# A change to a kernel

A Trainium2 kernel in raw Bass. Each change is traced through the code before it is run; then its result is given, and at the end why.

## The inputs

From the reference program:

~~~python
kernel_name = 'mk_sandwich_d2_jaxref_r8_98d689'
~~~

The reference program's inputs, by name, type and shape:

~~~text
L0_attn_batch: float32 [16, 512, 128]
L0_attn_W_qkv: float32 [128, 384]
L0_attn_u_qkv: float32 [384]
L0_attn_sigma_qkv: float32 [1]
L0_attn_W_proj: float32 [128, 128]
L0_attn_u_proj: float32 [128]
L0_attn_sigma_proj: float32 [1]
L0_ffn_W_gate: float32 [128, 8]
L0_ffn_W1: float32 [8, 128, 512]
L0_ffn_b1: float32 [8, 512]
L0_ffn_W2: float32 [8, 512, 128]
L0_ffn_b2: float32 [8, 128]
L1_attn_Wq: float32 [128, 128]
L1_attn_bq: float32 [128]
L1_attn_Wk: float32 [128, 128]
L1_attn_bk: float32 [128]
L1_attn_Wv: float32 [128, 128]
L1_attn_bv: float32 [128]
L1_attn_Wo: float32 [128, 128]
L1_attn_bo: float32 [128]
L1_attn_pos_emb: float32 [1, 8, 125]
L1_ffn_Win: float32 [128, 64]
L1_ffn_bin_: float32 [64]
L1_ffn_W1: float32 [64, 16]
L1_ffn_b1: float32 [64, 16]
L1_ffn_W2: float32 [64, 16]
L1_ffn_b2: float32 [64]
L1_ffn_Wout: float32 [64, 128]
L1_ffn_bout: float32 [128]
~~~

## The kernel

This version passes the check below. Parts that the changes do not touch are left out, as marked.

~~~python
import concourse.bass as bass
from concourse import mybir
from contextlib import ExitStack
F32 = mybir.dt.float32
BF16 = mybir.dt.bfloat16
ALU = mybir.AluOpType
ACT = mybir.ActivationFunctionType
AX = mybir.AxisListType
P = 128
S, N, D = 16, 512, 128
C = N // P
T = S * C
H, HD = 16, 8
SCALE = HD ** -0.5
EPS = 1e-5
E, HID = 8, 512
F = HID // P
PARTS = 6
KS = PARTS * HD
MR = 3
NPOS = S
# ... lines 22 to 24 left out
LOWEST = -3.4028e38
class Ticks:
    def __init__(self, sem, base=0):
        self.sem, self.base, self.n = sem, base, 0
    def __call__(self, instruction, by=1):
        instruction.then_inc(self.sem, by)
# ... lines 31 to 33 left out
def await_(eng, passed, sem, value):
    eng.wait_ge(sem, value)
    eng.sem_inc(passed, 1)
def load_and_prepare(nc, a, t, sem):
# ... lines 38 to 44 left out
    with ExitStack() as ctx:
        def sb(name, shape, dt=F32):
            return ctx.enter_context(nc.sbuf_tensor(name, shape, dt))
        def ps(name):
            return ctx.enter_context(nc.psum_tensor(name, [P, 512], F32))
# ... lines 50 to 87 left out
        with nc.Block() as block:
            @block.sync
            def _(sp):
                for dst, src in norm_loads:
                    sp.dma_start(dst, src).then_inc(s_norm, 16)
                sp.dma_start(x_sb[:, :, 0, :], x_in[0]).then_inc(t.first_x_loaded, 16)
                sp.dma_start(x_sb[:, :, 1, :], x_in[1]).then_inc(t.second_x_loaded, 16)
                for dst, src in attn_loads:
                    sp.dma_start(dst, src).then_inc(s_attn, 16)
# ... lines 97 to 99 left out
            def _(pool):
# ... lines 101 to 103 left out
                done(pool.memset(t.causal[:, :], 0.0))
                done(pool.memset(head_of[:, :], 1.0))
# ... lines 106 to 112 stand in the diff
                                        base=0, pattern=[[-HD, H]], channel_multiplier=1))
                pool.wait_ge(s_pool, done.value())
                done(pool.affine_select(out=head_of[:, :], in_=head_of[:, :], compare_op=ALU.is_ge, fill=0.0,
# ... lines 116 to 122 stand in the diff
                pool.memset(t.v_ext[:, :, :, :, HD:HD + 1], 1.0)
                pool.memset(t.minus_half[:, :], -0.5)
# ... lines 125 to 131 left out
            def _(act):
                for dst, src in ffn_loads:
                    act.dma_start(dst, src).then_inc(s_ffn, 16)
# ... lines 135 to 137 left out
                act.activation(junk[:, 0:D], pb[:, 0:D], ACT.Square, accum_out=norms[:, 1:2]).then_inc(s_act, 1)
            @block.tensor
            def _(pe):
# ... lines 141 to 155 left out
            def _(dve):
# ... lines 157 to 211 left out
                dve.tensor_tensor(t.b_out[:, :], pd[:, 224:225], bout_col[:, :], ALU.add).then_inc(s_vec, 1)
R = S // C
G = 4
XE = 4
GROUPS = C * R
ORDER = [(0, 1), (1, 1), (0, 2), (0, 3), (1, 2), (1, 3)] + [(c, r) for c in (2, 3) for r in range(1, R)]
ROWS_FIRST = 4
# ... lines 219 to 225 stand in the diff
    class m:
        pass
# ... lines 228 to 238 left out
    m.passed = {k: sem("passed2_" + k) for k in ("vector", "scalar", "pool", "sync")}
    passed = m.passed
    m.xn1, m.xn1_t, m.xn1_t2 = sb("xn1", [P, G, D]), sb("xn1_t", [P, N]), sb("xn1_t2", [P, N])
    m.xe, m.hidden, m.total = sb("xe", [P, XE, N]), sb("hidden", [P, 4, N]), sb("total", [P, G, D])
# ... lines 243 to 262 left out
    def p_means(pool):
        pool.memset(minus_mean, -1.0 / D).then_inc(m.s_means, 1)
        pool.memset(plus_mean, 1.0 / D).then_inc(m.s_means, 1)
        pool.memset(m.ones_row[:, :], 1.0).then_inc(m.s_means, 1)
    def pe_columns(pe, e, bank):
        if e == 0:
            pe.wait_ge(t.experts_loaded, 32 * E)
            pe.wait_ge(m.s_means, 3)
            pe.wait_ge(m.s_b1, 16)
        else:
            pe.wait_ge(m.s_biased, e)
        pe.matmul(bank[:, :], minus_mean, t.w1[:, e, :], start=True, stop=False)
        pe.matmul(bank[:, :], plus_mean, b1_row[:, e, :], start=False, stop=True).then_inc(m.s_columns, 1)
    def pe_attention_columns(pe, n, bank):
        weights, biases = ((t.w_at, t.b_at), (t.w_kink, t.b_kink))[n]
        width = (3 * D, 2 * NPOS * H)[n]
        pe.wait_ge(m.s_biased, E + n)
        pe.matmul(bank[:, 0:width], minus_mean, weights[:, :], start=True, stop=False)
        pe.matmul(bank[:, 0:width], plus_mean, biases[0:1, :], start=False, stop=True).then_inc(m.s_columns, 1)
    def v_biased_attention(dve, n, bank):
        weights, width = ((t.w_at, 3 * D), (t.w_kink, 2 * NPOS * H))[n]
        dve.wait_ge(m.s_columns, E + n + 1)
        dve.tensor_tensor(weights[:, :], weights[:, :], bank[:, 0:width], ALU.add).then_inc(m.s_biased, 1)
    def v_biased_weights(dve, e, bank):
        dve.wait_ge(m.s_columns, e + 1)
        dve.tensor_tensor(t.w1[:, e, :], t.w1[:, e, :], bank[:, :], ALU.add).then_inc(m.s_biased, 1)
    def v_row_stats(dve, j):
# ... lines 290 to 294 left out
        for n in range(G):
            ins = dve.bn_aggr(mv_p[:, n, :], stats_p[:, n, :])
        ins.then_inc(m.s_var_p, 1)
    def p_root(pool, mv, r, shift, s_var, s_shift, s_rstd, j):
        await_(pool, passed["pool"], s_var, j + 1)
        pool.tensor_scalar(shift[:, :], mv[:, :, 0], -1.0, None, ALU.mult)
        pool.tensor_scalar(r[:, :], mv[:, :, 1], EPS, None, ALU.add).then_inc(s_shift, 1)
# ... lines 302 to 313 left out
    def a_rows(act, j):
        await_(act, passed["scalar"], m.s_rstd_p, j + 1)
        for n in range(G):
            ins = act.activation(m.xn1[:, n, :], tile(j, n), ACT.Identity, scale=rstd_p[:, n:n + 1], bias=shift_p[:, n:n + 1])
        ins.then_inc(m.s_xnp, 1)
    def pe_turn_rows(pe, j, bank, s_fill):
        pe.wait_ge(m.s_xnp, j + 1)
        for n in range(G):
            mm = pe.transpose(bank[:, n * P:(n + 1) * P], m.xn1[:, n, :], t.ident[:, :])
        mm.then_inc(s_fill, 1)
    def pe_gates(pe, bank, s_fill):
        for n in range(G):
            mm = pe.matmul(bank[:, n * E:(n + 1) * E], m.xn1_t2[:, n * P:(n + 1) * P], t.w_gate[:, :], start=True, stop=True)
# ... lines 327 to 353 left out
    def pe_mask(pe, j, bank, s_fill):
        pe.wait_ge(m.s_mask, j + 1)
        for n in range(G):
            mm = pe.transpose(bank[0:E, n * P:(n + 1) * P], gexp[:, n, :], t.ident[:, :])
        mm.then_inc(s_fill, 1)
    def a_mask(act, bank, s_fill, fill, s_read):
        await_(act, passed["scalar"], s_fill, fill)
# ... lines 361 to 382 left out
    def p_weighted_rows(pool, x):
# ... lines 384 to 389 left out
        if x >= XE:
            await_(pool, passed["pool"], m.s_h, F * (x - XE + 1))
        pool.tensor_tensor(m.xe[:, x % XE, :], m.xn1_t[:, :], m.mask_all[:, e, :], ALU.mult).then_inc(m.s_xe, 1)
    def pe_hidden(pe, q, bank, freed):
# ... lines 394 to 400 left out
        pe.matmul(bank[:, :], t.w1[:, x % E, f * P:(f + 1) * P], m.xe[:, x % XE, :], start=True, stop=True).then_inc(m.s_h, 1)
    def a_relu(act, q, bank):
# ... lines 403 to 405 left out
        act.activation(m.hidden[:, q % 4, :], bank[:, :], ACT.Relu).then_inc(m.s_relu, 1)
    def pe_expert(pe, q, bank):
# ... lines 408 to 415 left out
        for n in range(G):
            mm = pe.matmul(bank[:, n * P:(n + 1) * P], m.hidden[:, q % 4, n * P:(n + 1) * P], t.w2[:, k, :],
                           start=False, stop=(k == E * F - 1), skip_group_check=True)
        mm.then_inc(m.s_y, 1)
    def a_total(act, j, bank):
        if j > 0:
            await_(act, passed["scalar"], m.s_x1, j)
        await_(act, passed["scalar"], m.s_y, E * F * (j + 1))
        act.activation(m.total[:, :, :], bank[:, :].rearrange("p (g d) -> p g d", g=G), ACT.Copy).then_inc(m.s_total, 1)
    def v_sum_stats(dve, j):
# ... lines 426 to 431 left out
        for n in range(G):
            ins = dve.bn_aggr(mv_e[:, n, :], stats_e[:, n, :])
        ins.then_inc(m.s_var_e, 1)
    def a_sum_scale(act, j):
        await_(act, passed["scalar"], m.s_total, j + 1)
        await_(act, passed["scalar"], m.s_rstd_e, j + 1)
        for n in range(G):
            ins = act.activation(m.total[:, n, :], m.total[:, n, :], ACT.Identity, scale=rstd_e[:, n:n + 1], bias=shift_e[:, n:n + 1])
        ins.then_inc(m.s_y1, 1)
    def v_sum_add(dve, j):
        dve.wait_ge(m.s_y1, j + 1)
        dve.tensor_tensor(block(j), block(j), m.total[:, :, :], ALU.add).then_inc(m.s_x1, 1)
    m.pe_attention_columns, m.v_biased_attention = pe_attention_columns, v_biased_attention
    m.d_biases, m.p_means, m.pe_columns, m.v_biased_weights = d_biases, p_means, pe_columns, v_biased_weights
    m.v_row_stats, m.p_row_root, m.a_rows, m.pe_turn_rows = v_row_stats, p_row_root, a_rows, pe_turn_rows
# ... lines 447 to 449 left out
    m.a_total, m.v_sum_stats, m.p_sum_root, m.a_sum_scale, m.v_sum_add = a_total, v_sum_stats, p_sum_root, a_sum_scale, v_sum_add
    return m
# ... lines 452 to 464 stand in the diff
    x_t = t.x[:, :, :].rearrange("p (c s) d -> p c s d", s=S)
    s_scores, s_tile_max = sem("scores_for_maxima"), sem("tile_maxima")
# ... lines 467 to 469 left out
    s_st, s_exp, s_masked = sem("scores_turned"), sem("exp_done"), sem("diagonal_masked")
    s_av, s_v, s_vext = sem("values_product"), sem("values_projected"), sem("values_placed")
# ... lines 472 to 480 left out
    passed = {k: sem("passed_" + k) for k in ("tensor", "vector", "scalar", "pool", "sync")}
# ... lines 482 to 498 left out
    def fill_no(b, name):
        return before_fills.index(name) if b < 0 else first_fill[b] + fills_of(b).index(name)
    with ExitStack() as ctx:
        def sb(name, shape, dt=F32):
            return ctx.enter_context(nc.sbuf_tensor(name, shape, dt))
        s_bank = ctx.enter_context(nc.psum_tensor("scores", [P, 2, 512], F32))
        st_bank = ctx.enter_context(nc.psum_tensor("turned", [P, 2, 512], F32))
        o_bank = ctx.enter_context(nc.psum_tensor("o_bank", [P, 512], F32))
        misc = ctx.enter_context(nc.psum_tensor("misc", [P, 512], F32))
        h_bank = ctx.enter_context(nc.psum_tensor("hidden_bank", [P, 512], F32))
        y_bank = m.y_bank
        mx, mres = sb("maxima", [P, 2, 2, 2, NQ]), sb("max_rest", [P, 2, 2 * NQ])
        mparts = sb("max_parts", [P, 2, MR, 2 * NQ], BF16)
        mrows = sb("max_rows", [4 * MR * NQ, 2, P], BF16)
        probs = sb("probs", [P, 4, TRI])
        outs, attn = sb("outs", [P, N]), sb("attn", [P, NQ, D])
        attn_t, rden = sb("attn_t", [P, N]), sb("rden", [P, NQ, 4])
        rest, xn = attn_t, attn_t[:, :].rearrange("p (c d) -> p c d", d=D)
        xn_t, y = sb("xn_t", [P, N]), m.xn1
        stats, mv, rstd = sb("stats", [P, NQ, 6]), sb("mv", [P, NQ, 2]), sb("rstd", [P, NQ])
# ... lines 519 to 565 stand in the diff
            pe.wait_ge(s_o_copied, 4 * b + w + 2)
            pe_fill_wait(pe, fill)
            for qt in range(NQ):
                mm = pe.transpose(misc[:, qt * P:(qt + 1) * P], outs[:, qt * P:(qt + 1) * P], t.ident[:, :])
            mm.then_inc(s_misc, 1)
        def pe_project_in(pe, b, piece, fill):
            pe_fill_wait(pe, fill)
            if piece == 0:
                pe.wait_ge(s_xn, b + 1)
                for c in range(NQ):
                    mm = pe.transpose(misc[:, c * P:(c + 1) * P], xn[:, c, :], t.ident[:, :])
            else:
                mm = pe.matmul(misc[:, :], t.w_qkv[:, (piece - 1) * D:piece * D], xn_t[:, :], start=True, stop=True)
            mm.then_inc(s_misc, 1)
        def pe_project_values(pe, next_fill):
            pe_fill_wait(pe, next_fill)
            for c in range(NQ):
                mm = pe.matmul(misc[:, c * P:(c + 1) * P], xn_t[:, c * P:(c + 1) * P], t.w_qkv[:, 2 * D:3 * D],
                               start=True, stop=True)
            mm.then_inc(s_v, 1)
        def pe_project_out(pe, piece, fill):
            pe_fill_wait(pe, fill)
            for c in range(NQ):
                tile = misc[:, c * P:(c + 1) * P]
                if piece == 0:
                    mm = pe.transpose(tile, attn[:, c, :], t.ident[:, :])
                else:
                    mm = pe.matmul(tile, attn_t[:, c * P:(c + 1) * P], t.w_proj[:, :], start=True, stop=True)
            mm.then_inc(s_misc, 1)
# ... lines 595 to 654 stand in the diff
            own(dve.reciprocal(rden[:, :, :], tb[:, :, :, HD]))
            dve.wait_ge(s_vec, own.value())
            out = attn[:, :, 32 * w:32 * w + 32].rearrange("p q (g d) -> p q g d", d=HD)
            dve.tensor_tensor(out, tb[:, :, :, 0:HD], rden[:, :, :].unsqueeze(3).broadcast_to([P, NQ, 4, HD]),
                              ALU.mult).then_inc(s_misc_read, 1)
        def v_stats(dve, own, rows, st, m, which):
            for c in range(NQ):
                own(dve.bn_stats(st[:, c, :], rows(c)))
            await_(dve, passed["vector"], s_vec, own.value())
            for c in range(NQ):
                ins = dve.bn_aggr(m[:, c, :], st[:, c, :])
            ins.then_inc(s_var[which], 1)
        def v_norm_in(dve, b):
# ... lines 668 to 670 left out
            for c in range(NQ):
                ins = dve.tensor_scalar(xn[:, c, :], x_t[:, c, b, :], mv[:, c, 0:1], rstd[:, c:c + 1],
                                        ALU.subtract, ALU.mult)
            ins.then_inc(s_xn, 1)
        def v_first_part(dve, own, b, k, fill):
            dve.wait_ge(s_misc, fill + 1)
# ... lines 677 to 683 left out
        def v_out_stats(dve, own, fill):
            dve.wait_ge(s_misc_read, fill + 2)
            v_stats(dve, own, lambda c: y[:, c, :], stats2, mv2, "out")
        def v_out_add(dve, own, b):
            dve.wait_ge(s_rstd["out"], b + 1)
            for c in range(NQ):
                ins = dve.tensor_scalar(y[:, c, :], y[:, c, :], mv2[:, c, 0:1], rstd2[:, c:c + 1],
                                        ALU.subtract, ALU.mult)
            own(ins)
            dve.wait_ge(s_vec, own.value())
            dve.tensor_tensor(x_t[:, :, b, :], x_t[:, :, b, :], y[:, :, :], ALU.add).then_inc(s_row_done, 1)
# ... lines 695 to 728 stand in the diff
                        m.v_sum_stats(dve, item // (E * F) - 1)
                    if item is not None and item >= E * F and item % (E * F) == 3:
                        m.v_sum_add(dve, item // (E * F) - 1)
        def a_copy_max(act, b, w, fill):
            if not (isinstance(b, int) and 4 * b + w < 2):
                act.wait_ge(s_mrow[w % 2], 64 * b + 32 * (w // 2))
# ... lines 735 to 748 stand in the diff
            await_(act, passed["scalar"], s_av, 16 * b + 4 * w + 8)
            act.activation(outs[:, :], o_bank[:, :], ACT.Copy).then_inc(s_o_copied, 1)
        def a_copy_misc(act, dst, fill):
            await_(act, passed["scalar"], s_misc, fill + 1)
            act.activation(dst, misc[:, :], ACT.Copy).then_inc(s_misc_read, 1)
        def a_place_values(act, b, par):
            if not (isinstance(b, int) and b < 2):
                act.wait_ge(s_av, 16 * b - 12)
            await_(act, passed["scalar"], s_v, b + 1)
            act.activation(t.v_ext[:, par, :, :, 0:HD], misc[:, :].rearrange("p (c h d) -> p c h d", c=NQ, d=HD), ACT.Copy)\
               .then_inc(s_vext, 1)
        def a_copy_projection(act, b, fill):
            if not (isinstance(b, int) and b == 0):
                act.wait_ge(s_row_done, b)
            a_copy_misc(act, y[:, :, :].rearrange("p c d -> p (c d)"), fill)
        def turned_before(b, w, first):
            if w >= 2:
                return fill_no(b, f"turn{w - 2}")
            if w == 1:
                return None if first else fill_no(b, "turn3")
            return fill_no(b - 1, "turn2")
# ... lines 770 to 800 stand in the diff
                    item = item_at(b, w, s)
                    if item is not None and item >= E * F and item % (E * F) == 0:
                        m.a_total(act, item // (E * F) - 1, y_bank)
                    if item is not None and item >= E * F and item % (E * F) == 2:
                        m.a_sum_scale(act, item // (E * F) - 1)
                    if item is not None and item % (E * F) == 28:
# ... lines 807 to 831 stand in the diff
            await_(pool, passed["pool"], s_split, 3 * quad + 2)
            pool.tensor_copy(mparts[:, :, 1, :], mres[:, :, :]).then_inc(s_split, 1)
            await_(pool, passed["pool"], s_split, 3 * quad + 3)
            pool.tensor_tensor(mparts[:, :, 2, :], mres[:, :, :], mparts[:, :, 1, :], ALU.subtract).then_inc(s_mparts, 1)
        def p_rstd(pool, m, r, which, b):
            await_(pool, passed["pool"], s_var[which], b + 1)
            pool.tensor_scalar(r[:, :], m[:, :, 1], EPS, None, ALU.add).then_inc(s_shifted[which], 1)
            await_(pool, passed["pool"], s_shifted[which], b + 1)
            pool.tensor_tensor(r[:, :], r[:, :], t.minus_half[:, :], ALU.pow).then_inc(s_rstd[which], 1)
        def p_parts(pool, b, k, fill):
            await_(pool, passed["pool"], s_misc_read, fill + 2)
            pool.tensor_copy(parts[k][:, 1, :], rest[:, :]).then_inc(s_rest[k], 1)
            await_(pool, passed["pool"], s_rest[k], b + 1)
            pool.tensor_tensor(parts[k][:, 2, :], rest[:, :], parts[k][:, 1, :], ALU.subtract).then_inc(s_parts[k], 1)
# ... lines 846 to 868 stand in the diff
                        m.p_sum_root(pool, item // (E * F) - 1)
                    if item is not None and item % F == 2 and item < EARLY_ITEMS:
                        m.p_weighted_rows(pool, item // F + 1)
        def d_max_rows(sp, par, w, fill):
            await_(sp, passed["sync"], s_misc_read, fill + 2)
            for e in range(2):
                lo = 64 * e + KS
                sp.dma_start(t.q_stack[lo:lo + MR, par, 2 * w:2 * w + 2, :], mrows[2 * MR * NQ * e:2 * MR * NQ * (e + 1), w % 2, :])\
# ... lines 877 to 881 left out
        def d_load(sp, b, par):
# ... lines 883 to 889 stand in the diff
                    sp.dma_start(stack[64 * e:64 * e + KS, par, :, :], src[e]).then_inc(s_stack, 16)
        def d_row(sp, b, par, first=False, late=False, last=False):
            late = late or last
            if not last:
                d_load(sp, b + 1, 1 - par)
            for w in range(1, QUADS):
                d_max_rows(sp, par, w, fill_no(b, f"max{w}"))
# ... lines 897 to 919 left out
        with nc.Block() as block:
            @block.tensor
            def _(pe):
                pe.sem_inc(s_av, 4)
                for piece in range(3):
                    pe_project_in(pe, 0, piece, fill_no(-1, f"row0_in{piece}"))
                pe_project_values(pe, fill_no(-1, "in0"))
# ... lines 927 to 938 stand in the diff
                pe_project_out(pe, 0, fill_no(S - 1, "last_out0"))
                pe_tail_items(pe, 4, 6)
                pe_project_out(pe, 1, fill_no(S - 1, "last_out1"))
# ... lines 942 to 944 left out
            def _(dve):
# ... lines 946 to 953 left out
                v_stats(dve, own, lambda c: x_t[:, c, 1, :], stats, mv, "in")
# ... lines 955 to 962 stand in the diff
                v_out_stats(dve, own, fill_no(S - 1, "last_out1"))
                v_out_add(dve, own, S - 1)
            @block.scalar
            def _(act):
                act.sem_inc(s_exp, 2)
# ... lines 968 to 980 left out
            def _(pool):
# ... lines 982 to 995 left out
            def _(sp):
# ... lines 997 to 1009 left out
class Step:
    def __init__(self, first_item=None, items=0, summed=None, keys=None, gates=None, attend=None, finish=None):
        self.first_item, self.items, self.summed, self.keys = first_item, items, summed, keys
        self.gates, self.attend, self.finish = gates, attend, finish
# ... lines 1014 to 1023 left out
    def product_at(self, k):
        n = self.index_at(k)
        if n is None and self.items:
            last = k - (32 if self.items == 24 else self.items)
# ... lines 1028 to 1033 left out
    gates = {0: 9, 1: 10, 3: 11, 4: 12, 5: 13, 7: 14, 8: 15}
# ... lines 1035 to 1040 left out
def experts_and_mixing(nc, a, t, m, sem, out):
# ... lines 1042 to 1058 left out
    passed = {k: sem("passed1_" + k) for k in ("vector", "scalar", "pool", "sync")}
# ... lines 1060 to 1066 left out
    with ExitStack() as ctx:
        def sb(name, shape, dt=F32):
            return ctx.enter_context(nc.sbuf_tensor(name, shape, dt))
        banks = [ctx.enter_context(nc.psum_tensor(f"rest_bank{i}", [P, 512], F32)) for i in range(7)]
        h_bank, m1, k_bank, y2_bank, m2, w_bank = banks[0:2], banks[2], banks[3], banks[4], banks[5], banks[6]
# ... lines 1072 to 1385 left out
        def a_step(act, step, before):
# ... lines 1387 to 1442 left out
            if attend:
                await_(act, passed["scalar"], s_shifted, i + 1)
                act.activation(acc[:, :, :, :], acc[:, :, :, :], ACT.Exp).then_inc(s_p, 1)
            if finish:
                a_scale2(act, i, 3, lambda j: m2[:, j * P:(j + 1) * P], y2).then_inc(s_m2_read, 1)
        def p_rstd(pool, mv, r, nm, s_var, s_pool, s_rstd, number):
            await_(pool, passed["pool"], s_var, number)
            pool.tensor_scalar(nm[:, :], mv[:, :, 0], -1.0, None, ALU.mult)
            pool.tensor_scalar(r[:, :], mv[:, :, 1], EPS, None, ALU.add).then_inc(s_pool, 1)
# ... lines 1452 to 1497 left out
        with nc.Block() as block:
            @block.tensor
            def _(pe):
# ... lines 1501 to 1504 left out
            def _(dve):
# ... lines 1506 to 1508 left out
            def _(act):
# ... lines 1510 to 1514 left out
            def _(pool):
# ... lines 1516 to 1518 left out
            def _(sp):
# ... lines 1520 to 1522 left out
def build(nc, a, out):
    with ExitStack() as ctx:
        class t:
            pass
        def sb(name, shape, dt=F32):
            return ctx.enter_context(nc.sbuf_tensor(name, shape, dt))
        def sem(name):
# ... lines 1530 to 1537 stand in the diff
        t.w_in, t.s_in, t.b_in = sb("w_in", [P, P]), sb("s_in", [P, K2]), sb("b_in", [P, K2])
        t.w_out, t.b_out = sb("w_out", [P, K2, D]), sb("b_out", [P, 1])
        t.minus_half = sb("minus_half", [P, C])
# ... lines 1541 to 1552 stand in the diff
            causal_attention(nc, a, t, m, sem)
        experts_and_mixing(nc, a, t, m, sem, out)
_INS = [
    'L0_attn_batch', 'L0_attn_W_qkv', 'L0_attn_u_qkv', 'L0_attn_sigma_qkv',
    'L0_attn_W_proj', 'L0_attn_u_proj', 'L0_attn_sigma_proj', 'L0_ffn_W_gate',
    'L0_ffn_W1', 'L0_ffn_b1', 'L0_ffn_W2', 'L0_ffn_b2',
# ... lines 1559 to 1580 left out
~~~

## The check

Each version is built for the chip and then run in the instruction-level simulator with its race detector on. The run must end, and the outputs must be finite and agree with the reference within bounds. A version can fail by a data race, a semaphore race, a deadlock, NaN or inf, wrong values, a read of memory that it has not written, or a refusal by the build. The simulator fills memory that was never written with NaN and refuses most reads of bytes that still belong to an earlier tile. The race detector takes semaphore waits and drains, with what follows from them, as order. Queue order serves between TensorE's matmuls and transposes, except in the row-tile case below; on another engine it does not order a compute instruction's write after an earlier compute instruction's read, whatever the distance. It also counts as data races, when nothing orders them, two engines on one PSUM bank and 32-partition quadrant, reads included; two matmuls from different row tiles of one tiling mode into one bank and quadrant; and two Pool instructions in which different Q7 cores both read or both write the same 16 partitions, the cores being counted from each operand's start partition. A wait on an engine's compute instruction covers its earlier compute instructions. Most reads of SBUF or PSUM bytes last written under another tensor's name are refused, padding included.

## Change 1, to the kernel above

~~~diff
--- before.py
+++ after.py
@@ -106,7 +106,7 @@
                 pool.wait_ge(s_pool, done.value())
                 done(pool.affine_select(out=t.ident[:, :], in_=t.ident[:, :], compare_op=ALU.not_equal, fill=1.0,
                                         base=0, pattern=[[-1, P]], channel_multiplier=1))
-                last = t.causal[:, :]
+                last = t.causal[:, N - P:N]
                 done(pool.affine_select(out=last, in_=last, compare_op=ALU.is_ge, fill=NEG,
                                         base=0, pattern=[[-1, P]], channel_multiplier=1))
                 done(pool.affine_select(out=head_of[:, :], in_=head_of[:, :], compare_op=ALU.is_ge, fill=0.0,
@@ -116,7 +116,6 @@
                                         base=HD - 1, pattern=[[HD, H]], channel_multiplier=-1))
                 assert done.n == 8
                 done(pool.tensor_copy(t.ident16[:, :], t.ident[:, :]))
-                pool.tensor_copy(t.causal16[:, :], last)
                 done(pool.memset(t.k_stack[:, :, :, :], -1.0))
                 done(pool.memset(t.v_ext[:, :, :, :, :], 0.0))
                 pool.wait_ge(s_pool, done.value())
@@ -219,7 +218,8 @@
 EARLY = 6
 EARLY_ITEMS = 4 * E * EARLY + 20
 TAIL_ITEMS = 12
-FIRST_ITEM_STEP = 32 * 2 + 24
+FIRST_ITEM_QUAD = 4 * 2 + 3
+ITEM_UNITS = (0, 1, 2, 3)
 GATES_IN_ROW = {2: 0, 3: 1, 5: 2, 7: 3, 9: 4, 11: 5, 13: 6}
 HIGH_AFTER = {(2, 3): 0, (4, 3): 1, (6, 3): 2, (8, 3): 3, (10, 3): 4, (12, 3): 5, (14, 3): 6}
 def experts(nc, a, t, sem, sb, bank):
@@ -452,13 +452,15 @@
 NQ = 4
 PAIRS = H // 2
 QUADS = PAIRS // 2
-STEPS = 2 * NQ
-AHEAD = 14
-KEYS_AT = [0, 512, 896, 1152]
+UNITS = 5
+PIECES = [[(0, 0, 0)], [(0, 1, 0)], [(1, 0, 0), (3, 0, 384)], [(1, 1, 0), (3, 1, 384)], [(2, 0, 0), (2, 1, 256)]]
+KEYS_AT = [0, 512, 1024, 896]
 TRI = 1280
+VALUES_ORDER = [0, 1, 3, 2]
+MASKS_BEFORE = [2, 5, 7, 6]
 def item_at(b, w, s):
-    g = STEPS * (QUADS * b + w) + s - FIRST_ITEM_STEP
-    return g // 2 if g >= 0 and g % 2 == 0 else None
+    quad = QUADS * b + w - FIRST_ITEM_QUAD
+    return len(ITEM_UNITS) * quad + ITEM_UNITS.index(s) if quad >= 0 and s in ITEM_UNITS else None
 def causal_attention(nc, a, t, m, sem):
     scratch = {k: nc.dram_tensor("stack_" + k, [H, PARTS, HD, N], BF16, kind="Internal").ap() for k in "qk"}
     part_of = {"q": [0, 0, 0, 1, 1, 2], "k": [0, 1, 2, 0, 1, 0]}
@@ -519,47 +521,48 @@
         stats2, mv2, rstd2 = sb("stats2", [P, NQ, 6]), sb("mv2", [P, NQ, 2]), sb("rstd2", [P, NQ])
         parts = {k: sb("parts_" + k, [P, MR, N], BF16) for k in "qk"}
         turned_max = misc[0:4 * MR * NQ, 0:P // 2].bitcast(BF16)
-        def ahead(b, w, s, by):
-            g = STEPS * w + s + by
-            return b + g // (STEPS * QUADS), g // STEPS % QUADS, g % STEPS
+        def later(b, w):
+            return (b, w + 2) if w < 2 else (b + 1, w - 2)
         def pe_fill_wait(pe, number):
             pe.wait_ge(s_misc_read, number + 1)
         def pe_scores(pe, b, par, w, s):
-            qt, p = NQ - 1 - s // 2, s % 2
-            width, u = (qt + 1) * P, 2 * w + p
             if w == 0 and s == 0:
                 pe.wait_ge(s_stack, 64 * b + 64)
-            if 32 * b + 8 * w + s > 0:
-                pe.wait_ge(s_tile_max, 32 * b + 8 * w + s)
-            for e in range(2):
-                pe.matmul(s_bank[:, e, 0:width], t.q_stack[64 * e:64 * e + KS, par, u, qt * P:(qt + 1) * P],
-                          t.k_stack[64 * e:64 * e + KS, par, u, 0:width], start=True, stop=False, skip_group_check=True)
-            for e in range(2):
-                mm = pe.matmul(s_bank[:, e, width - P:width], t.ident16[:, :], t.causal16[:, :],
-                               start=False, stop=True, skip_group_check=True)
+            if 20 * b + 5 * w + s > 0:
+                pe.wait_ge(s_tile_max, 20 * b + 5 * w + s)
+            for kt, p, at in PIECES[s]:
+                qt, u = NQ - 1 - kt, 2 * w + p
+                width = (qt + 1) * P
+                for e in range(2):
+                    mm = pe.matmul(s_bank[:, e, at:at + width], t.q_stack[64 * e:64 * e + KS, par, u, qt * P:(qt + 1) * P],
+                                   t.k_stack[64 * e:64 * e + KS, par, u, 0:width], start=True, stop=True)
             mm.then_inc(s_scores, 1)
         def pe_turn_max(pe, b, w, fill):
             await_(pe, passed["tensor"], s_mparts, 4 * b + w + 1)
             await_(pe, passed["tensor"], s_misc_read, fill + 1)
             pe.transpose(turned_max, mparts[:, :, :, :].rearrange("p e r q -> p (e r q)"), t.ident16[:, :]).then_inc(s_misc, 1)
         def pe_scores_turned(pe, b, par, w, s):
-            kt, p = s // 2, s % 2
-            u = 2 * w + p
             if s == 0:
                 pe.wait_ge(s_mrow[w % 2], 64 * b + 32 * (w // 2) + 32)
-            for e in range(2):
-                pe.wait_ge(s_exp, 64 * b + 16 * w + 2 * s + e + 1)
-                pe.matmul(st_bank[:, e, 0:N - kt * P], t.k_stack[64 * e:64 * e + KS + MR, par, u, kt * P:(kt + 1) * P],
-                          t.q_stack[64 * e:64 * e + KS + MR, par, u, kt * P:N], start=True, stop=True).then_inc(s_st, 1)
+            last_piece = len(PIECES[s]) - 1
+            for n, (kt, p, at) in enumerate(PIECES[s]):
+                u, width = 2 * w + p, N - kt * P
+                for e in range(2):
+                    if n == 0:
+                        pe.wait_ge(s_exp, 40 * b + 10 * w + 2 * s + e + 1)
+                    mm = pe.matmul(st_bank[:, e, at:at + width], t.k_stack[64 * e:64 * e + KS + MR, par, u, kt * P:(kt + 1) * P],
+                                   t.q_stack[64 * e:64 * e + KS + MR, par, u, kt * P:N], start=True, stop=True)
+                    if n == last_piece:
+                        mm.then_inc(s_st, 1)
         def pe_values(pe, b, par, w, kt):
             if kt == 0:
                 if w == 0:
                     pe.wait_ge(s_vext, b + 1)
                 pe.wait_ge(s_o_copied, 4 * b + w + 1)
-            pe.wait_ge(s_masked, 32 * b + 8 * w + 2 * kt + 2)
+            pe.wait_ge(s_masked, 28 * b + 7 * w + MASKS_BEFORE[kt])
             for g in range(4):
                 mm = pe.matmul(o_bank[32 * g:32 * g + 32, kt * P:N], t.v_ext[:, par, kt, 4 * w + g, :],
-                               probs[:, g, KEYS_AT[kt]:KEYS_AT[kt] + N - kt * P], start=(kt == 0), stop=(kt == NQ - 1),
+                               probs[:, g, KEYS_AT[kt]:KEYS_AT[kt] + N - kt * P], start=(kt == 0), stop=(kt == VALUES_ORDER[-1]),
                                skip_group_check=True)
             mm.then_inc(s_av, 1)
         def pe_turn_outputs(pe, b, w, fill):
@@ -595,60 +598,68 @@
         def pe_row(pe, b, par, first=False, late=False, last=False):
             late, gates = late or last, GATES_IN_ROW.get(b)
             for w in range(QUADS):
-                for s in range(STEPS):
+                for s in range(UNITS):
                     pe_scores_turned(pe, b, par, w, s)
-                    bb, ww, ss = ahead(b, w, s, AHEAD)
-                    if not (last and STEPS * w + s + AHEAD >= STEPS * QUADS):
-                        pe_scores(pe, bb, par if STEPS * w + s + AHEAD < STEPS * QUADS else 1 - par, ww, ss)
-                    if s in (3, 5, 7):
-                        pe_values(pe, b, par, w, (s - 3) // 2)
-                    if s == 1 and w > 0:
-                        pe_values(pe, b, par, w - 1, 3)
-                    if s == 1 and w == 0 and not first:
-                        pe_values(pe, b - 1, 1 - par, QUADS - 1, 3)
-                    if w == 0 and s == 3 and not last:
+                    if not (last and w >= 2):
+                        bb, ww = later(b, w)
+                        pe_scores(pe, bb, par if bb == b else 1 - par, ww, s)
+                    if s == 0 and w > 0:
+                        pe_values(pe, b, par, w - 1, 2)
+                    if s == 0 and w == 0 and not first:
+                        pe_values(pe, b - 1, 1 - par, QUADS - 1, 2)
+                    if s == 2:
+                        pe_values(pe, b, par, w, 0)
+                    if s == 4:
+                        pe_values(pe, b, par, w, 1)
+                        pe_values(pe, b, par, w, 3)
+                    if w == 0 and s == 1 and not last:
                         pe_project_values(pe, fill_no(b, "max1"))
-                    if w == 0 and s == 5 and not last:
+                    if w == 0 and s == 2 and not last:
                         pe.wait_ge(s_vext, b + 2)
-                    if s == 5 and w < 3:
+                    if s == 2 and w < 3:
                         pe_turn_max(pe, b, w + 1, fill_no(b, f"max{w + 1}"))
-                    if s == 5 and w == 3 and not last:
+                    if s == 2 and w == 3 and not last:
                         pe_turn_max(pe, b + 1, 0, fill_no(b, "max0"))
-                    if s == 6 and w > 0:
+                    if s == 3 and w > 0:
                         pe_turn_outputs(pe, b, w - 1, fill_no(b, f"turn{w - 1}"))
-                    if s == 6 and w == 0 and not first:
+                    if s == 3 and w == 0 and not first:
                         pe_turn_outputs(pe, b - 1, 3, fill_no(b, "turn3"))
-                    if w == 1 and s in (1, 3) and not first:
-                        pe_project_out(pe, s // 2, fill_no(b, f"out{s // 2}"))
-                    if w == 2 and s in (1, 3) and not late:
-                        pe_project_in(pe, b + 2, s // 2, fill_no(b, f"in{s // 2}"))
-                    if w == 3 and s == 1 and not late:
+                    if w == 2 and s in (0, 1) and not late:
+                        pe_project_in(pe, b + 2, s, fill_no(b, f"in{s}"))
+                    if w == 3 and s == 0 and not late:
                         pe_project_in(pe, b + 2, 2, fill_no(b, "in2"))
-                    if gates is not None and w == 0 and s == 7:
+                    if gates is not None and w == 0 and s == 4:
                         pe_fill_wait(pe, fill_no(b, "rows_turned"))
                         m.pe_turn_rows(pe, gates, misc, s_misc)
                     if gates is not None and w == 1 and s == 0:
                         pe_fill_wait(pe, fill_no(b, "gates"))
                         m.pe_gates(pe, misc, s_misc)
-                    if gates is not None and w == 1 and s == 7:
+                    if gates is not None and w == 1 and s == 4:
                         pe_fill_wait(pe, fill_no(b, "mask"))
                         m.pe_mask(pe, gates, misc, s_misc)
-                    if b == 1 and s in (0, 4):
-                        m.pe_columns(pe, 2 * w + s // 4, h_bank)
-                    if b == 2 and w == 0 and s in (0, 4):
-                        m.pe_attention_columns(pe, s // 4, h_bank)
+                    if b == 1 and s in (0, 3):
+                        m.pe_columns(pe, 2 * w + s // 3, h_bank)
+                    if b == 2 and w == 0 and s in (0, 3):
+                        m.pe_attention_columns(pe, s // 3, h_bank)
                     item = item_at(b, w, s)
                     if item is not None and 0 < item <= EARLY_ITEMS:
                         m.pe_expert(pe, item - 1, y_bank)
                     if item is not None and item < EARLY_ITEMS:
                         m.pe_hidden(pe, item, h_bank, item)
+                    if w == 1 and s in (0, 1) and not first:
+                        pe_project_out(pe, s, fill_no(b, f"out{s}"))
         def v_maxima(dve, b, w, s):
-            qt, p = NQ - 1 - s // 2, s % 2
             if s == 0 and not (isinstance(b, int) and 4 * b + w < 2):
                 dve.wait_ge(s_mparts, 4 * b + w - 1)
-            dve.wait_ge(s_scores, 32 * b + 8 * w + s + 1)
-            dve.tensor_reduce(mx[:, w % 2, :, p, qt], s_bank[:, :, 0:(qt + 1) * P], AX.X, ALU.max)\
-               .then_inc(s_tile_max, 1)
+            dve.wait_ge(s_scores, 20 * b + 5 * w + s + 1)
+            for kt, p, at in PIECES[s]:
+                qt = NQ - 1 - kt
+                width = (qt + 1) * P
+                for e in range(2):
+                    scores = s_bank[:, e, at:at + width]
+                    ins = dve.tensor_tensor_reduce(scores, scores, t.causal[:, N - width:N], 1.0, LOWEST, ALU.add, ALU.max,
+                                                   mx[:, w % 2, e, p, qt:qt + 1])
+            ins.then_inc(s_tile_max, 1)
         def v_norm_outputs(dve, own, w, fill):
             dve.wait_ge(s_misc, fill + 1)
             tb = misc[:, :].rearrange("p (q g r) -> p q g r", q=NQ, g=4)
@@ -695,34 +706,34 @@
         def v_row(dve, b, own, first=False, late=False, last=False):
             late, gates = late or last, GATES_IN_ROW.get(b)
             for w in range(QUADS):
-                for s in range(STEPS):
-                    if not (last and STEPS * w + s + AHEAD >= STEPS * QUADS):
-                        v_maxima(dve, *ahead(b, w, s, AHEAD))
-                    if s == 7 and (w > 0 or not first):
+                for s in range(UNITS):
+                    if not (last and w >= 2):
+                        v_maxima(dve, *later(b, w), s)
+                    if s == 3 and (w > 0 or not first):
                         v_norm_outputs(dve, own, (w - 1) % QUADS, fill_no(b, f"turn{(w - 1) % QUADS}"))
-                    if first and w == 1 and s == 2:
+                    if first and w == 1 and s == 1:
                         dve.wait_ge(t.rest_x_loaded, 16 * (S - 2))
-                    if w == 1 and s == 2 and not late:
+                    if w == 1 and s == 1 and not late:
                         v_stats(dve, own, lambda c, b=b: x_t[:, c, b + 2, :], stats, mv, "in")
-                    if w == 1 and s == 5 and not first:
+                    if w == 1 and s == 2 and not first:
                         v_out_stats(dve, own, fill_no(b, "out1"))
-                    if w == 1 and s == 7 and not late:
+                    if w == 1 and s == 4 and not late:
                         v_norm_in(dve, b + 2)
                     if w == 2 and s == 0 and not first:
                         v_out_add(dve, own, b - 1)
-                    if w == 2 and s == 4 and not late:
+                    if w == 2 and s == 1 and not late:
                         v_first_part(dve, own, b + 2, "q", fill_no(b, "in1"))
-                    if w == 3 and s == 2 and not late:
+                    if w == 3 and s == 0 and not late:
                         v_first_part(dve, own, b + 2, "k", fill_no(b, "in2"))
-                    if b == 1 and s in (1, 5):
+                    if b == 1 and s in (1, 4):
                         m.v_biased_weights(dve, 2 * w + s // 4, h_bank)
-                    if b == 2 and w == 0 and s in (1, 5):
+                    if b == 2 and w == 0 and s in (1, 4):
                         m.v_biased_attention(dve, s // 4, h_bank)
-                    if gates is not None and w == 0 and s == 2:
+                    if gates is not None and w == 0 and s == 1:
                         m.v_row_stats(dve, gates)
                     if gates is not None and w == 1 and s == 0:
                         m.v_gates(dve, gates, misc, s_misc, fill_no(b, "gates") + 1, s_misc_read)
-                    if gates is not None and w == 1 and s == 4:
+                    if gates is not None and w == 1 and s == 3:
                         m.v_mask(dve, gates)
                     item = item_at(b, w, s)
                     if item is not None and item >= E * F and item % (E * F) == 1:
@@ -735,14 +746,19 @@
             await_(act, passed["scalar"], s_misc, fill + 1)
             act.activation(mrows[:, w % 2, :], turned_max, ACT.Copy).then_inc(s_misc_read, 1)
         def a_exp(act, b, w, s):
-            kt, p = s // 2, s % 2
-            width = N - kt * P
-            if p == 0:
-                act.wait_ge(s_av, 16 * b + 4 * w + kt + 1)
+            first_kt, p = PIECES[s][0][:2]
+            if s != 1 and s != 3:
+                act.wait_ge(s_av, 16 * b + 4 * w + (1, None, 3, None, 4)[s])
             for e in range(2):
-                await_(act, passed["scalar"], s_st, 64 * b + 16 * w + 2 * s + e + 1)
-                act.activation(probs[:, 2 * p + e, KEYS_AT[kt]:KEYS_AT[kt] + width], st_bank[:, e, 0:width], ACT.Exp,
-                               scale=SCALE).then_inc(s_exp, 1)
+                await_(act, passed["scalar"], s_st, 40 * b + 10 * w + 2 * s + e + 1)
+                if s < 4:
+                    at = KEYS_AT[first_kt]
+                    dst, src = probs[:, 2 * p + e, at:at + N], st_bank[:, e, :]
+                else:
+                    at = KEYS_AT[2]
+                    dst = probs[:, :, :].rearrange("p (a e) k -> p a e k", e=2)[:, :, e, at:at + 2 * P]
+                    src = st_bank[:, e, :].rearrange("p (a k) -> p a k", a=2)
+                act.activation(dst, src, ACT.Exp, scale=SCALE).then_inc(s_exp, 1)
         def a_copy_outputs(act, b, w, turned=None):
             if turned is not None:
                 act.wait_ge(s_misc, turned + 1)
@@ -770,31 +786,31 @@
         def a_row(act, b, par, first=False, late=False, last=False):
             late, gates = late or last, GATES_IN_ROW.get(b)
             for w in range(QUADS):
-                for s in range(STEPS):
-                    a_exp(act, b, w, s)
-                    if w == 0 and s == 3 and not last:
-                        a_place_values(act, b + 1, 1 - par)
-                    if s == 2 and w > 0:
-                        a_copy_outputs(act, b, w - 1, turned_before(b, w, first))
-                    if s == 2 and w == 0 and not first:
-                        a_copy_outputs(act, b - 1, 3, turned_before(b, w, first))
-                    if s == 5 and w < 3:
-                        a_copy_max(act, b, w + 1, fill_no(b, f"max{w + 1}"))
-                    if s == 5 and w == 3 and not last:
-                        a_copy_max(act, b + 1, 0, fill_no(b, "max0"))
+                for s in range(UNITS):
                     if w == 1 and s == 1 and not first:
                         a_copy_misc(act, attn_t[:, :], fill_no(b, "out0"))
-                    if w == 1 and s == 3 and not first:
+                    if w == 1 and s == 2 and not first:
                         a_copy_projection(act, b - 1, fill_no(b, "out1"))
-                    if w == 2 and s == 1 and not late:
+                    a_exp(act, b, w, s)
+                    if s == 1 and w > 0:
+                        a_copy_outputs(act, b, w - 1, turned_before(b, w, first))
+                    if s == 1 and w == 0 and not first:
+                        a_copy_outputs(act, b - 1, 3, turned_before(b, w, first))
+                    if w == 0 and s == 1 and not last:
+                        a_place_values(act, b + 1, 1 - par)
+                    if s == 2 and w < 3:
+                        a_copy_max(act, b, w + 1, fill_no(b, f"max{w + 1}"))
+                    if s == 2 and w == 3 and not last:
+                        a_copy_max(act, b + 1, 0, fill_no(b, "max0"))
+                    if w == 2 and s == 0 and not late:
                         a_copy_misc(act, xn_t[:, :], fill_no(b, "in0"))
+                    if gates is not None and w == 0 and s == 3:
+                        m.a_rows(act, gates)
                     if gates is not None and w == 0 and s == 4:
-                        m.a_rows(act, gates)
-                    if gates is not None and w == 0 and s == 7:
                         a_copy_misc(act, m.xn1_t2[:, :], fill_no(b, "rows_turned"))
-                    if gates is not None and w == 1 and s == 2:
+                    if gates is not None and w == 1 and s == 1:
                         m.a_gate_exp(act, gates)
-                    if gates is not None and w == 1 and s == 7:
+                    if gates is not None and w == 1 and s == 4:
                         m.a_mask(act, misc, s_misc, fill_no(b, "mask") + 1, s_misc_read)
                     if gates == 0 and w == 2 and s == 0:
                         m.a_expert_rows(act, 0)
@@ -807,25 +823,24 @@
                         m.a_expert_rows(act, item // (E * F) + 1)
                     if item is not None and item < EARLY_ITEMS:
                         m.a_relu(act, item, h_bank)
-                    if first:
-                        k = STEPS * w + s
-                        if k % 4 == 2:
-                            u = k // 4
-                            act.dma_start(t.w1[:, u, :], a["L0_ffn_W1"][u]).then_inc(t.experts_loaded, 16)
-                            act.dma_start(t.w2[:, F * u:F * u + F, :], a["L0_ffn_W2"][u].rearrange("(f p) d -> p f d", p=P))\
-                               .then_inc(t.experts_loaded, 16)
+                    if first and s in (1, 3):
+                        u = 2 * w + s // 3
+                        act.dma_start(t.w1[:, u, :], a["L0_ffn_W1"][u]).then_inc(t.experts_loaded, 16)
+                        act.dma_start(t.w2[:, F * u:F * u + F, :], a["L0_ffn_W2"][u].rearrange("(f p) d -> p f d", p=P))\
+                           .then_inc(t.experts_loaded, 16)
         def p_mask(pool, b, w, s):
-            kt, p = s // 2, s % 2
-            await_(pool, passed["pool"], s_exp, 64 * b + 16 * w + 2 * s + 4)
-            diagonal = probs[:, 2 * p:2 * p + 2, KEYS_AT[kt]:KEYS_AT[kt] + P]
-            pool.affine_select(out=diagonal, in_=diagonal, compare_op=ALU.is_ge, fill=0.0, base=0,
-                               pattern=[[0, 2], [1, P]], channel_multiplier=-1).then_inc(s_masked, 1)
+            await_(pool, passed["pool"], s_exp, 40 * b + 10 * w + 2 * s + 4)
+            for kt, p, _ in PIECES[s] if s < 4 else PIECES[s][:1]:
+                heads = slice(2 * p, 2 * p + 2) if s < 4 else slice(0, 4)
+                diagonals = probs[:, heads, KEYS_AT[kt]:KEYS_AT[kt] + P]
+                pool.affine_select(out=diagonals, in_=diagonals, compare_op=ALU.is_ge, fill=0.0, base=0,
+                                   pattern=[[0, heads.stop - heads.start], [1, P]], channel_multiplier=-1).then_inc(s_masked, 1)
         def p_split_maxima(pool, b, w, turned):
             maxima = mx[:, w % 2, :, :, :].rearrange("p e a q -> p e (a q)")
             quad = 4 * b + w
             if turned is not None:
                 await_(pool, passed["pool"], s_misc, turned + 1)
-            await_(pool, passed["pool"], s_tile_max, 8 * quad + 8)
+            await_(pool, passed["pool"], s_tile_max, 5 * quad + 5)
             pool.tensor_copy(mparts[:, :, 0, :], maxima).then_inc(s_split, 1)
             await_(pool, passed["pool"], s_split, 3 * quad + 1)
             pool.tensor_tensor(mres[:, :, :], maxima, mparts[:, :, 0, :], ALU.subtract).then_inc(s_split, 1)
@@ -846,23 +861,23 @@
         def p_row(pool, b, first=False, late=False, last=False):
             late, gates = late or last, GATES_IN_ROW.get(b)
             for w in range(QUADS):
-                for s in range(STEPS):
+                for s in range(UNITS):
                     p_mask(pool, b, w, s)
-                    if s == 2 and w < 3:
+                    if s == 1 and w < 3:
                         p_split_maxima(pool, b, w + 1, fill_no(b - 1, "max0") if w == 0 else fill_no(b, f"max{w}"))
-                    if s == 2 and w == 3 and not last:
+                    if s == 1 and w == 3 and not last:
                         p_split_maxima(pool, b + 1, 0, fill_no(b, "max3"))
-                    if w == 1 and s == 3 and not late:
+                    if w == 1 and s == 2 and not late:
                         p_rstd(pool, mv, rstd, "in", b + 2)
-                    if w == 1 and s == 6 and not first:
+                    if w == 1 and s == 3 and not first:
                         p_rstd(pool, mv2, rstd2, "out", b - 1)
-                    if w == 2 and s == 5 and not late:
+                    if w == 2 and s == 2 and not late:
                         p_parts(pool, b + 2, "q", fill_no(b, "in1"))
-                    if w == 3 and s == 3 and not late:
+                    if w == 3 and s == 1 and not late:
                         p_parts(pool, b + 2, "k", fill_no(b, "in2"))
-                    if gates is not None and w == 0 and s == 3:
+                    if gates is not None and w == 0 and s == 2:
                         m.p_row_root(pool, gates)
-                    if gates == 0 and w == 2 and s == 6:
+                    if gates == 0 and w == 2 and s == 4:
                         m.p_weighted_rows(pool, 0)
                     item = item_at(b, w, s)
                     if item is not None and item >= E * F and item % (E * F) == 1:
@@ -883,7 +898,7 @@
             await_(sp, passed["sync"], s_written["q"], 96 * b + 96)
             await_(sp, passed["sync"], s_written["k"], 96 * b + 96)
             if not (isinstance(b, int) and b < 2):
-                await_(sp, passed["sync"], s_st, 64 * b - 64)
+                await_(sp, passed["sync"], s_st, 40 * b - 40)
             for k, stack in (("q", t.q_stack), ("k", t.k_stack)):
                 src = scratch[k].rearrange("(u e) r d n -> e (r d) u n", e=2)
                 for e in range(2):
@@ -927,12 +942,12 @@
                 pe.wait_ge(s_vext, 1)
                 for piece in range(3):
                     pe_project_in(pe, 1, piece, fill_no(-1, f"in{piece}"))
-                for g in range(AHEAD):
-                    pe_scores(pe, 0, 0, g // STEPS, g % STEPS)
-                    if g == 11:
+                for g in range(2 * UNITS):
+                    pe_scores(pe, 0, 0, g // UNITS, g % UNITS)
+                    if g == 7:
                         pe_turn_max(pe, 0, 0, fill_no(-1, "max0"))
                 all_rows(pe, pe_row)
-                pe_values(pe, S - 1, 1, QUADS - 1, 3)
+                pe_values(pe, S - 1, 1, QUADS - 1, 2)
                 pe_tail_items(pe, 0, 2)
                 pe_turn_outputs(pe, S - 1, 3, fill_no(S - 1, "last_turn3"))
                 pe_tail_items(pe, 2, 4)
@@ -955,8 +970,8 @@
                 v_norm_in(dve, 1)
                 v_first_part(dve, own, 1, "q", fill_no(-1, "in1"))
                 v_first_part(dve, own, 1, "k", fill_no(-1, "in2"))
-                for g in range(AHEAD):
-                    v_maxima(dve, 0, g // STEPS, g % STEPS)
+                for g in range(2 * UNITS):
+                    v_maxima(dve, 0, g // UNITS, g % UNITS)
                 for b in range(S):
                     v_row(dve, b, own, first=(b == 0), late=(b == S - 2), last=(b == S - 1))
                 v_norm_outputs(dve, own, 3, fill_no(S - 1, "last_turn3"))
@@ -1530,8 +1545,7 @@
             return ctx.enter_context(nc.semaphore(name))
         t.x = sb("x", [P, T, D])
         t.ident, t.ident16 = sb("ident", [P, P]), sb("ident16", [P, P], BF16)
-        t.w_at, t.b_at = sb("w_at", [P, 3 * D]), sb("b_at", [P, 3 * D])
-        t.w_kink, t.b_kink = sb("w_kink", [P, 2 * NPOS * H]), sb("b_kink", [P, 2 * NPOS * H])
+        t.w_at, t.w_kink = sb("w_at", [P, 3 * D]), sb("w_kink", [P, 2 * NPOS * H])
         t.w_o, t.b_o = sb("w_o", [P, D]), sb("b_o", [P, D])
         t.w_gate, t.w1, t.w2 = sb("w_gate", [P, E]), sb("w1", [P, E, HID]), sb("w2", [P, E * F, D])
         t.b2 = sb("b2", [E, D])
@@ -1541,12 +1555,13 @@
         t.first_x_loaded, t.second_x_loaded, t.rest_x_loaded = sem("first_x_loaded"), sem("second_x_loaded"), sem("rest_x_loaded")
         t.experts_loaded = sem("expert_weights_loaded")
         m = experts(nc, a, t, sem, sb, ctx.enter_context(nc.psum_tensor("experts_bank", [P, 512], F32)))
+        t.b_at, t.b_kink = m.hidden[:, 0, 0:3 * D], m.hidden[:, 1, 0:2 * NPOS * H]
         with ExitStack() as first:
             def sb0(name, shape, dt=F32):
                 return first.enter_context(nc.sbuf_tensor(name, shape, dt))
             t.w_qkv, t.w_proj = sb0("w_qkv", [P, 3 * D]), sb0("w_proj", [P, D])
             t.ones = sb0("ones", [P, P])
-            t.causal, t.causal16 = sb0("causal", [P, P]), sb0("causal16", [P, P], BF16)
+            t.causal = sb0("causal", [P, N])
             t.q_stack, t.k_stack = sb0("q_stack", [P, 2, PAIRS, N], BF16), sb0("k_stack", [P, 2, PAIRS, N], BF16)
             t.v_ext = sb0("v_ext", [P, 2, NQ, H, 32])
             load_and_prepare(nc, a, t, sem)
~~~

### Trace

1. Hunks in order.
- Setup: the `causal` triangle moves to the last 128 of 512 columns, and `causal16` goes.
- Constants: items indexed by quad; `UNITS`, `PIECES`, `KEYS_AT`, `VALUES_ORDER`, `MASKS_BEFORE`.
- PE: scores (`s_bank`, `s_tile_max`, `s_scores`), turned scores (`st_bank`, `s_exp`, `s_st`), values (`o_bank`, `s_masked`, `s_av`), order of `misc` fills.
- DVE: `tensor_tensor_reduce` in place on `s_bank`, row schedule.
- ACT: `a_exp` into `probs`, schedule, expert loads.
- Pool: `p_mask`, `s_tile_max` target, schedule.
- SP: `s_st` target.
- Prologue of 10 units, tail value 2.
- `b_at`, `b_kink` become views of `m.hidden`.

2. Setup. `memset(t.causal[:, :], 0.0)` covers all 512 columns. The select on columns 384:512 follows `pool.wait_ge(s_pool, done.value())` and puts NEG where j > i. The number of `done` calls before `assert done.n == 8` is unchanged, since the removed copy was not counted. DVE now reads `causal`, in a later Block than the one that wrote it. `minus_half` and the ones of `v_ext` cross the same Block boundary. Space falls: causal +1536, causal16 −256, biases −1536−2048 bytes.

3. Score pieces. With kt=1 the width is 384 at 0, and kt=3 has 128 at 384. With kt=2 there are two of 256, at 0 and 256. Each fills 512 columns of one bank. Does a second `start=True` destroy the first piece? The Trainium skill's PSUM page says that it clears bits, not data, and neither piece accumulates later. Bank e is written only from row tile 64e, so different row tiles never meet in a bank.

4. Score semaphores. Unit n=20b+5w+s waits `s_tile_max` ≥ n, so every earlier unit has been reduced. DVE waits `s_scores` ≥ n+1, and there is one increment per unit on the last matmul. At n=0 no wait is needed; at n=319 the wait is 319. The reduce has one PSUM input (`scores`) and one SBUF input (`causal`), with an fp32 PSUM output, which VectorE may do. `causal[:, N - width:N]` puts the triangle on the diagonal block. `mx` columns are distinct per (e, p, qt): 16 per quad, all written by five units. The guard `s_mparts` ≥ 4b+w−1 means that quad Q−2 has been split. Pool waits 5·quad+5, which is all of that quad.

5. Turned scores and exp. `act.sem_inc(s_exp, 2)` gives a base of 2. After unit (Q,s,e) the count is 10Q+2s+e+3. PE waits 10Q+2s+e+1, which is the previous unit's read of bank e. `s_st` gains two per unit, on the last piece for e=0 and then e=1; ACT waits 10Q+2s+e+1. Where a unit has two pieces, the first matmul of bank e precedes the incrementing one in PE order. The waits match at Q=0 (1 and 2 against the base 2) and at Q=63.

6. `probs` layout. s=2 writes columns 512:1024, which puts kt=1 at 512 and kt=3 at 896. s=4 writes 1024:1280 for both p through the `(a e)` view, and 2p+e matches. `TRI` is 1280.

7. Masks. Increments per quad are 1,1,2,2,1, which is 7. kt0 needs 2; kt1 (p1) is the fifth, kt3 (p1) the sixth, kt2 the seventh. `MASKS_BEFORE = [2, 5, 7, 6]` agrees. `p_mask` waits 10Q+2s+4, both e of that unit.

8. `probs` overwrite. The base of `s_av` is 4 and the order is 0,1,3,2. The previous quad's kt0 is done at 4Q+1, kt3 at 4Q+3, kt2 at 4Q+4. The waits at s=0, 2, 4 are exactly these, and s=1 and 3 follow their partners on ACT. kt2 is issued at PE s=0 of the next quad, so ACT's s=4 wait does not stand ahead of it. `a_copy_outputs` waits 4Q+8, all four products. kt0 at s=2 waits for the copy made by ACT at s=1.

9. Do the `misc` fills keep their numbering? Old PE order: max1, turn3, rows_turned, gates, out0, out1, max2, turn0, mask, in0, in1, max3, turn1, in2, max0, turn2. New: w0 s2, s3, s4; w1 s0 (gates, then out0 at the foot of the step), s1 out1, s2, s3, s4; w2 s0, s1, s2, s3; w3 s0, s2, s3. It is the same order, and ACT and DVE read in it too.

10. Cycles. ACT waits for out0 before `a_exp` (w1, s1). PE issues out0 at the end of s=0, after gates, whose read by DVE stands at w1 s0. out1 comes at the end of PE s=1 and needs only ACT's out0 copy, which is at the head of ACT s=1. `pe_expert(item - 1)` needs the relu of an earlier step. `turn_max` at s=2 needs the Pool split at s=1, whose maxima ended a quad earlier. Place-values at ACT w0 s=1 needs `s_av` 16b+4, given by PE at w0 s=0. No cycle appears.

11. Shared buffers. `xn` is `attn_t`: DVE writes it at w1 s=4 after waiting for out1's read, which covers PE's reads. ACT's next write of `attn_t` follows out0, and PE before that waited on later Pool masks, covering `p_parts`. `y` is `m.xn1`: `a_rows` follows `v_row_stats`, which stands after `v_out_add` on DVE, and the copy of out1 follows PE's transpose of the rows.

12. Row load. `d_load` for row b needs rows through b−2 finished: 40(b−1) = 40b−40 agrees.

13. Items. Quad 11 is b=2, w=3, the old step 88. There are 53 quads of 4 items, which is 212 and equals `EARLY_ITEMS`. The residues 0,1,2,3 fall on s=0..3 and 28 on s=0. Columns `s // 3` at s=0,3 give 0,1; DVE `s // 4` at s=1,4 gives 0,1; expert loads u=0..7 are complete.

14. Bias views. Is `m.hidden` overwritten before the biases are read? The reads are at b=2, w=0; relu item 0 is at w=3 and waits on a later PE matmul. The tensor name is the same for both. The load lines and phase-two lines are left out; the printed use folds the biases into the weights, after which nothing printed reads them.

15. Weighing: the riskiest new access is the in-place `tensor_tensor_reduce` on `s_bank`, closed by `pe.wait_ge(s_tile_max, 20 * b + 5 * w + s)` and the `s_scores` wait. Every rescaled count agrees, so the forecast is a pass; the residue is the bias views against unseen lines.

Verdict before the run: it passes the check (chance of passing: 82 in 100).

### Result

The version passed the check. It also gave the right result on a Trainium2 chip.

## Why change 1 passed

A near version failed with a data race:

~~~text
RaceCondition: Single-core race (core 0)
WRITE(masked_scores) without proper synchronization with prior op WRITE(masked_scores) which is DVE instruction #92, but this WRITE is only synchronized with DVE instructions through #90.
[cut]
~~~

From that version to this one:

~~~diff
--- before.py
+++ after.py
@@ -510,5 +510,4 @@
         h_bank = ctx.enter_context(nc.psum_tensor("hidden_bank", [P, 512], F32))
         y_bank = m.y_bank
-        masked_scores = sb("masked_scores", [P, N], BF16)
         mx, mres = sb("maxima", [P, 2, 2, 2, NQ]), sb("max_rest", [P, 2, 2 * NQ])
         mparts = sb("max_parts", [P, 2, MR, 2 * NQ], BF16)
@@ -658,6 +657,6 @@
                 width = (qt + 1) * P
                 for e in range(2):
-                    ins = dve.tensor_tensor_reduce(masked_scores[:, at:at + width], s_bank[:, e, at:at + width],
-                                                   t.causal[:, N - width:N], 1.0, LOWEST, ALU.add, ALU.max,
+                    scores = s_bank[:, e, at:at + width]
+                    ins = dve.tensor_tensor_reduce(scores, scores, t.causal[:, N - width:N], 1.0, LOWEST, ALU.add, ALU.max,
                                                    mx[:, w % 2, e, p, qt:qt + 1])
             ins.then_inc(s_tile_max, 1)
~~~

The riskiest place is the output that `tensor_tensor_reduce` must write besides its maximum.

In the near version it was one tile, `masked_scores`, indexed by `at` but not by `e`. Both trips of `for e in range(2)` wrote the same columns, with no wait between them. The message reports exactly that kind of pair: a write of `masked_scores` after DVE #92, synchronized only through #90. The part shown does not name the later instruction; the pair is likely the e=0 and e=1 writes of one unit. The rule comes from the check: between compute instructions waits and drains give order, and queue order serves only TensorE's matmuls and transposes, except in the row-tile case.

Here the output is `scores = s_bank[:, e, at:at + width]`. Within a unit the two e take different banks, and two pieces take disjoint columns (0:384 and 384:512, or 0:256 and 256:512). Between units, DVE's `dve.wait_ge(s_scores, 20 * b + 5 * w + s + 1)` follows PE's wait on `s_tile_max` for every earlier unit, so old and new writes of a bank are ordered.

The input and output patterns are identical. Only `scores` is read from PSUM and the output is fp32, as the Trainium skill's PSUM page requires. The next `start=True` matmul overwrites the altered scores. This version is also right on the chip.

The trace in hindsight. Steps 3 and 4 decide it: disjoint columns and separate banks within a unit, and the `s_tile_max` to `s_scores` chain between units. Step 15 names the in-place reduce as the riskiest access, though no step spells out DVE writing after DVE, which is what the near version broke.

The recount agrees: 320 units, 16 maxima and 7 masks per quad, 40 `s_st` increments per row, 53 quads of 4 items making 212.

Step 14 rested on left-out lines: the bias loads and phase two. The pass settles that doubt for the check, and the right result on the chip agrees.

To carry over. When a VectorE instruction gains a full-size output that nobody reads, check that repeated writes of it are disjoint or ordered by a wait; an index missing from its slice (here `e`) makes two neighbours on the queue race.
